# ScalarE prologue of the second (Strassen-style) product: preparing the first x operand halves before the steady-state loop

A Trainium2 kernel in raw Bass, reviewed for correctness before it was run.

## The reference

~~~python
import numpy as np
import jax
import jax.numpy as jnp
def _softmax(x, axis=-1):
    return jax.nn.softmax(x, axis=axis)
def _gelu(x):
    return jax.nn.gelu(x, approximate=True)
def _silu(x):
    return jax.nn.silu(x)
def _sigmoid(x):
    return jax.nn.sigmoid(x)
def _layernorm(x, axis=-1, eps=1e-05):
    m = jnp.mean(x, axis=axis, keepdims=True)
    v = jnp.var(x, axis=axis, keepdims=True)
    return (x - m) / jnp.sqrt(v + eps)
def _scatter_add(tgt, idx, src, axis=0):
    return tgt.at[idx].add(src)
def _segment_sum(src, seg, n):
    return jax.ops.segment_sum(src, seg, n)
kernel_name = 'mk_cond_resid_d2_seqx_r2_b19722'
def setup_inputs(seed: int=0):
    np.random.seed(seed)
    _w = jnp.asarray
    def _rec_inputs():
        import jax
        import jax.numpy as jnp
        _rk = jax.random.key(seed)
        x = -0.000125 + 0.9999 * jax.random.normal(jax.random.fold_in(_rk, 1), (8, 512, 2048), jnp.float32)
        _lenS = 512 - jax.random.randint(jax.random.fold_in(_rk, 7), (8,), 0, max(1, 512 // 4) + 1, jnp.int32)
        _lenS2 = 512 - jax.random.randint(jax.random.fold_in(_rk, 8), (8,), 0, max(1, 512 // 4) + 1, jnp.int32)
        itok_B_3_7 = jax.random.randint(jax.random.fold_in(_rk, 11), (8,), 3, 8, jnp.int32)
        itok_B_0_23 = jax.random.randint(jax.random.fold_in(_rk, 12), (8,), 0, 24, jnp.int32)
        return (x, itok_B_3_7, itok_B_0_23)
    x, itok_B_3_7, itok_B_0_23 = _rec_inputs()
    def _L0_cond_setup():
        import jax, jax.numpy as jnp
        import numpy as np
        MAX_LORAS, OUT, IN = (8, 2048, 2048)
        B, S = (4, 1024)
        key = jax.random.key(seed)
        k1, k2, k3 = jax.random.split(key, 3)
        x = jax.random.normal(k1, (B, S, IN), dtype=jnp.float32)
        weight = jax.random.normal(k2, (MAX_LORAS, OUT, IN), dtype=jnp.float32) * 0.02
        adapter_ids = jax.random.randint(k3, (B,), 0, MAX_LORAS, dtype=jnp.int32)
        return {'x': x, 'weight': weight, 'adapter_ids': adapter_ids}
    _L0_cond_all = _L0_cond_setup()
    _L0_cond_in = {k: v for k, v in _L0_cond_all.items() if k in ('weight',)}
    del _L0_cond_all
    def _L1_cond_setup():
        import jax, jax.numpy as jnp
        import numpy as np
        R = 16
        ALPHA = 32
        SCALING = ALPHA / R
        SLOTS = 32
        IN_F = 2048
        OUT_F = 2048
        B, T = (8, 512)
        key = jax.random.key(seed)
        k1, k2, k3, k4, k5, k6 = jax.random.split(key, 6)
        x = jax.random.normal(k1, (B, T, IN_F), dtype=jnp.float32)
        adapter_mapping = jax.random.randint(k2, (B,), 0, SLOTS, dtype=jnp.int32)
        W = jax.random.normal(k3, (OUT_F, IN_F), dtype=jnp.float32) * 0.02
        b = jax.random.normal(k4, (OUT_F,), dtype=jnp.float32) * 0.02
        lora_As = jax.random.normal(k5, (SLOTS, IN_F, R), dtype=jnp.float32) * 0.02
        lora_Bs = jax.random.normal(k6, (SLOTS, R, OUT_F), dtype=jnp.float32) * 0.02
        return {'x': x, 'adapter_mapping': adapter_mapping, 'W': W, 'b': b, 'lora_As': lora_As, 'lora_Bs': lora_Bs}
    _L1_cond_all = _L1_cond_setup()
    _L1_cond_in = {k: v for k, v in _L1_cond_all.items() if k in ('W', 'b', 'lora_As', 'lora_Bs')}
    del _L1_cond_all
    return {'x': x, 'itok_B_3_7': itok_B_3_7, 'itok_B_0_23': itok_B_0_23, 'L0_cond_weight': _L0_cond_in['weight'], 'L1_cond_W': _L1_cond_in['W'], 'L1_cond_b': _L1_cond_in['b'], 'L1_cond_lora_As': _L1_cond_in['lora_As'], 'L1_cond_lora_Bs': _L1_cond_in['lora_Bs']}
def reference(x, itok_B_3_7, itok_B_0_23, L0_cond_weight, L1_cond_W, L1_cond_b, L1_cond_lora_As, L1_cond_lora_Bs):
    import jax
    import jax.numpy as jnp
    def _L0_cond_ref(x, weight, adapter_ids):
        import jax, jax.numpy as jnp
        import numpy as np
        MAX_LORAS, OUT, IN = (8, 2048, 2048)
        B, S = (4, 1024)
        w = weight[adapter_ids]
        return jnp.einsum('bsi,boi->bso', x, w)
    def _L1_cond_ref(x, adapter_mapping, W, b, lora_As, lora_Bs):
        import jax, jax.numpy as jnp
        import numpy as np
        R = 16
        ALPHA = 32
        SCALING = ALPHA / R
        SLOTS = 32
        IN_F = 2048
        OUT_F = 2048
        B, T = (8, 512)
        base_out = jnp.einsum('bti,oi->bto', x, W) + b
        A = lora_As[adapter_mapping]
        Bm = lora_Bs[adapter_mapping]
        lora_h = jnp.einsum('bti,bir->btr', x, A)
        lora_out = jnp.einsum('btr,bro->bto', lora_h, Bm)
        return base_out + lora_out * SCALING
    x = x + _L0_cond_ref(x, L0_cond_weight, itok_B_3_7)
    x = x + _L1_cond_ref(x, itok_B_0_23, L1_cond_W, L1_cond_b, L1_cond_lora_As, L1_cond_lora_Bs)
    return x
_drawn_inputs = setup_inputs
def setup_inputs(seed=0):
    import zlib
    import numpy as np
    out = dict(_drawn_inputs(seed))
    spreads = {}
    factors = {'L1_cond_b': 5.385}
    for name, (base, spread) in spreads.items():
        noise = np.random.default_rng([zlib.crc32(name.encode()), seed]).standard_normal(out[name].shape)
        drawn = base * np.exp(spread * noise) if base else spread * noise
        out[name] = jnp.asarray(drawn.astype(out[name].dtype))
    for name, factor in factors.items():
        out[name] = (out[name] * factor).astype(out[name].dtype)
    return out
~~~

## The kernel before

This version read memory that it had not written, or went out of bounds:

~~~text
RuntimeError: Attempt to read data for sbuf tensor xc1 (id: 45) accessed memory that's potentially conflicting with
  - x_raw (line 84, 
~~~

~~~python
from contextlib import ExitStack
import concourse.bass as bass
from concourse import mybir
P = 128
F32 = mybir.dt.float32
F32R = mybir.dt.float32r
I32 = mybir.dt.int32
ALU = mybir.AluOpType
ACT = mybir.ActivationFunctionType
LORA_SCALING = 32.0 / 16.0
A_SUM = [(2, 0, ALU.subtract), (1, 3, ALU.subtract), (0, 3, ALU.add), (2, 3, ALU.add), (0, None, None),
         (0, 1, ALU.add), (3, None, None)]
S6, S7, S1, S3, S4 = range(5)
B_SUM = [S6, S7, S1, None, S3, None, S4]
B_PLAIN = [None, None, None, 0, None, 3, None]
INTO = [((3, 1),), ((0, 1),), ((0, 1), (3, 1)), ((2, 1), (3, -1)), ((1, 1), (3, 1)), ((0, -1), (1, 1)),
        ((0, -1), (2, -1))]
FIRST = [1, 4, 3, 0]
LAST = [6, 5, 6, 4]
BEGINS = [(S1, S4, S6), (S3,), (S7,), ()]
ADDS = [(), (S6,), (), (S1, S7)]
SUBTRACTS = [(), (), (S4,), (S3,)]
INNER = 7
IN_X = [True, False, True, False, True, True, False]
BEGIN = [True, True, False, False, False, False, True]
INNER_INTO = [0, 3, 1, 1, 3, 2, 0]
INNER_FIRST = [0, 2, 5, 1]
INNER_LAST = [6, 3, 5, 4]
PLACE = [0, 0, 0, 3, 1, 0, 2]
BANK_BEFORE = [2, 2, 2, 2, 2, 1, 3]
HAS_SUM = [False, True, True, False, True, True, False]
LOW_RANK = {(0, 4): 0, (0, 5): 4, (1, 4): 8, (1, 5): 12, (2, 0): 16, (2, 4): 20, (2, 5): 24, (3, 0): 28,
            (3, 4): 32, (3, 5): 36, (4, 4): 40, (4, 5): 44, (5, 0): 48, (5, 4): 52, (5, 5): 56, (6, 0): 60}
LOW_RANK_OF = [(3, 0), (1, 0), (1, 1), (3, 1), (0, 0), (2, 0), (2, 1), (0, 1)]
def build(nc, xT, ids0, ids1, w0T, w1T, bias, lora_a, lora_b, yT):
    NB, XC, _, KX, TOK = xT.shape
    ADAPTERS, NT, _, KT, _ = w0T.shape
    SLOTS, _, _, R = lora_a.shape
    HALF = KT // 2
    PARTS = 2
    KP = KT // PARTS
    NG = P // (2 * R)
    TILES = NB * NT
    Q = NT // 4
    OUTER = len(A_SUM)
    PER_GROUP = OUTER * INNER
    SEQ = (NB // 4) * PER_GROUP
    UNITS = OUTER * Q
    WL = 5
    BM = 3
    SPLITS = 2
    LOW = 4 * Q * 4
    def scratch(name, shape):
        return nc.dram_tensor(name, shape, F32, kind="Internal").ap()
    x1s = scratch("x1s", (NB, NT, P, TOK))
    xss = scratch("xss", (NB // 4, 5, 2, HALF, P, TOK))
    w1s = scratch("w1s", (PER_GROUP, Q, P, Q, P))
    hs = scratch("hs", (NB, P, TOK))
    bs = scratch("bs", (NB, 2, P, HALF * P))
    def x1_writes(n):
        quad = n % NT // HALF * 2 + n // NT % 4 // 2
        return 1 + len(BEGINS[quad] + ADDS[quad] + SUBTRACTS[quad])
    def x1_stores(n):
        return sum(x1_writes(i) for i in range(n % 2, n + 1, 2))
    def xc_sums(until):
        return sum(HAS_SUM[s % INNER] for s in range(until))
    def low_rank_tile(s):
        outer, j = divmod(s, INNER)
        first = LOW_RANK.get((outer % OUTER, j))
        return None if first is None else outer // OUTER * LOW + first
    def low_rank_place(i):
        group, e = divmod(i, LOW)
        quad, right = LOW_RANK_OF[e // HALF]
        row, m = divmod(e % HALF, Q)
        return group * 4 + quad % 2 * 2 + right, quad // 2 * HALF + e % HALF, quad, row * 2 + right, m
    with ExitStack() as ctx:
        def sem(name):
            return ctx.enter_context(nc.semaphore(name))
        bias_sb = ctx.enter_context(nc.sbuf_tensor("bias_sb", [P, NT], F32))
        ids_sb = ctx.enter_context(nc.sbuf_tensor("ids_sb", [1, 2, NB], I32))
        banks = [ctx.enter_context(nc.psum_tensor(f"bank{i}", [P, TOK], F32)) for i in range(8)]
        with ExitStack() as first:
            def sb1(name, shape, dt=F32):
                return first.enter_context(nc.sbuf_tensor(name, shape, dt))
            q_raw = [sb1(f"q_raw{i}", [P, 2, HALF, P]) for i in range(3)]
            sb1("q_rest", [P, 1920])
            x_raw = sb1("x_raw", [P, KT, TOK])
            w_raw = [sb1(f"w_raw{s}", [P, KT, P]) for s in range(2)]
            w_hi = [sb1("w_hi0", [P, KT, P], F32R)]
            x_hi = sb1("x_hi", [P, KT, TOK], F32R)
            x_lo = sb1("x_lo", [P, KT, TOK], F32R)
            w_hi.append(sb1("w_hi1", [P, KT, P], F32R))
            w_lo = [sb1(f"w_lo{s}", [P, KT, P], F32R) for s in range(2)]
            x1_raw = [sb1(f"x1_raw{s}", [P, TOK]) for s in range(2)]
            x1_hi = [sb1(f"x1_hi{s}", [P, TOK], F32R) for s in range(2)]
            x1_lo = [sb1(f"x1_lo{s}", [P, TOK], F32R) for s in range(2)]
            x1_neg = [sb1(f"x1_neg{s}", [P, TOK]) for s in range(2)]
            h_mix = sb1("h_mix", [P, TOK], F32R)
            a_raw = sb1("a_raw", [P, KT, R])
            a_mix = sb1("a_mix", [P, KT, NG, 2 * R], F32R)
            b_raw = sb1("b_raw", [P, HALF * P])
            b_mix = sb1("b_mix", [P, HALF * P], F32R)
        sums = banks[0:2]
        h_sum = banks[2]
        with ExitStack() as second:
            def sb2(name, shape, dt=F32):
                return second.enter_context(nc.sbuf_tensor(name, shape, dt))
            wl = [sb2(f"wl{i}", [P, 2, Q, P], F32R) for i in range(WL)]
            xq = [sb2("xq0", [P, Q, TOK])]
            hm = sb2("hm", [P, TOK], F32R)
            bm = [sb2(f"bm{i}", [P, P], F32R) for i in range(BM)]
            xc = [sb2(f"xc{i}", [P, 2, Q, TOK], F32R) for i in range(2)]
            xq.append(sb2("xq1", [P, Q, TOK]))
            xq3 = sb2("xq3", [P, Q, TOK])
            xq.append(sb2("xq2", [P, Q, TOK]))
            xq.append(xq3)
            c3 = sb2("c3", [P, 4, Q, TOK])
            c0 = sb2("c0", [P, 4, Q, TOK])
            c2 = sb2("c2", [P, 4, Q, TOK])
            c1 = sb2("c1", [P, 4, Q, TOK])
            c_sum = [c0, c1, c2, c3]
        bank_y, bank_x = banks[0:4], banks[4:8]
        ids_loaded = sem("ids_loaded")
        bias_loaded = sem("bias_loaded")
        w_loaded = [[sem(f"w_loaded{s}_{part}") for part in range(PARTS)] for s in range(2)]
        w_hi_done = sem("w_hi_done")
        w_ready = sem("w_ready")
        x_first = [sem(f"x_first{c}") for c in range(XC)]
        x_loaded = [sem(f"x_loaded{c}") for c in range(XC)]
        x_hi_done = sem("x_hi_done")
        x_ready = sem("x_ready")
        x_free = sem("x_free")
        tile_done = sem("tile_done")
        x1_sum = sem("x1_sum")
        x1_hi_done = sem("x1_hi_done")
        x1_neg_done = sem("x1_neg_done")
        x1_ready = sem("x1_ready")
        x1_stored = [sem(f"x1_stored{s}") for s in range(2)]
        a_loaded = sem("a_loaded")
        a_hi_done = sem("a_hi_done")
        a_ready = sem("a_ready")
        b_loaded = sem("b_loaded")
        b_hi_done = sem("b_hi_done")
        b_ready = sem("b_ready")
        h_part = sem("h_part")
        h_done = sem("h_done")
        h_hi_done = sem("h_hi_done")
        h_ready = sem("h_ready")
        h_stored = sem("h_stored")
        b_stored = sem("b_stored")
        q_loaded = [sem(f"q_loaded{i}") for i in range(3)]
        q_added = sem("q_added")
        q_stored = sem("q_stored")
        xq_loaded = [sem(f"xq_loaded{i}") for i in range(4)]
        wl_loaded = [sem(f"wl_loaded{i}") for i in range(WL)]
        wl_hi_done = sem("wl_hi_done")
        wl_ready = sem("wl_ready")
        hm_loaded = sem("hm_loaded")
        bm_loaded = [sem(f"bm_loaded{i}") for i in range(BM)]
        low_rank_done = sem("low_rank_done")
        low_rank_added = sem("low_rank_added")
        c_loaded = [[sem(f"c_loaded{q}_{i}") for i in range(4)] for q in range(4)]
        y_stored = [[sem(f"y_stored{q}_{i}") for i in range(4)] for q in range(4)]
        term_done = sem("term_done")
        xc_hi_done = sem("xc_hi_done")
        xc_ready = sem("xc_ready")
        acc_done = sem("acc_done")
        acc_free = sem("acc_free")
        def unit_quads(u):
            return [quad for quad in A_SUM[u // Q][:2] if quad is not None]
        def q_sum_count(u, step):
            return sum(len(unit_quads(i)) - 1 + 4 for i in range(u)) + (step > 0) * (len(unit_quads(u)) - 1) + (
                0, 0, 2, 3, 4)[step]
        def q_load_count(u, buf):
            return sum((v + i) % 3 == buf for v in range(u + 1) for i in range(len(unit_quads(v))))
        def piece(u, which):
            return q_raw[u % 3][:, which // 2, which % 2 * Q:(which % 2 + 1) * Q]
        q_store = [[(0, 0), (6, 1), (5, 3)], [(1, 3), (4, 2)], [(2, 0)], [(3, 1)]]
        Q_STORES = [3, 5, 6, 7]
        block = ctx.enter_context(nc.Block())
        @block.sync
        def _(sp):
            sp.dma_start(ids_sb[:, 0, :], ids0).then_inc(ids_loaded, 16)
            sp.dma_start(ids_sb[:, 1, :], ids1).then_inc(ids_loaded, 16)
            for c in range(2):
                sp.dma_start(x_raw[:, c * KX:(c + 1) * KX], xT[0, c]).then_inc(x_first[c], 16)
            sp.dma_start(bias_sb[:], bias).then_inc(bias_loaded, 16)
            sp.wait_ge(ids_loaded, 32)
            for b in range(NB):
                adapter = sp.value_load(ids_sb[0:1, 0, b:b + 1], min_val=0, max_val=ADAPTERS - 1)
                for t in range(NT):
                    n = b * NT + t
                    s = n % 2
                    if n >= 2:
                        sp.wait_ge(w_ready, (n - 1) * PARTS)
                    for part in range(PARTS):
                        ks = slice(part * KP, (part + 1) * KP)
                        sp.dma_start(w_raw[s][:, ks], w0T[bass.ds(adapter, 1), t, :, ks]
                                     .rearrange("a p k o -> (a p) k o")).then_inc(w_loaded[s][part], 16)
            def load_bm(i):
                b, o = low_rank_place(i)[0:2]
                sp.dma_start(bm[i % BM][:].bitcast(F32), bs[b, o // HALF, :, o % HALF * P:(o % HALF + 1) * P]
                             ).then_inc(bm_loaded[i % BM], 16)
            def load_hm(i):
                sp.dma_start(hm[:].bitcast(F32), hs[low_rank_place(i)[0]]).then_inc(hm_loaded, 16)
            sp.wait_ge(q_stored, UNITS * INNER * 16)
            for s in range(SEQ):
                for m in range(Q):
                    n = s * Q + m
                    if n >= WL:
                        sp.wait_ge(acc_done, n - WL + 1)
                    sp.dma_start(wl[n % WL][:, 1].bitcast(F32), w1s[s % PER_GROUP, m]).then_inc(wl_loaded[n % WL], 16)
                    if n == WL:
                        sp.wait_ge(b_stored, NB * 2 * 16)
                        for i in range(BM):
                            load_bm(i)
                        load_hm(0)
                    old = low_rank_tile((n - WL) // Q) if n >= WL else None
                    if old is not None:
                        i = old + (n - WL) % Q
                        sp.wait_ge(low_rank_done, i + 1)
                        if i + BM < 2 * LOW:
                            load_bm(i + BM)
                        if (i + 1) % NT == 0 and i + 1 < 2 * LOW:
                            sp.wait_ge(h_stored, NB * 16)
                            load_hm(i + 1)
        @block.gpsimd
        def _(pool):
            def load_x(b, c):
                pool.dma_start(x_raw[:, c * KX:(c + 1) * KX], xT[b, c]).then_inc(x_loaded[c], 16)
            def load_a(b):
                slot = pool.value_load(ids_sb[0:1, 1, b:b + 1], min_val=0, max_val=SLOTS - 1)
                pool.dma_start(a_raw[:], lora_a[bass.ds(slot, 1)]
                               .rearrange("s p k r -> (s p) k r")).then_inc(a_loaded, 16)
            def load_b(b, half):
                if 2 * b + half > 0:
                    pool.wait_ge(b_ready, 2 * b + half)
                slot = pool.value_load(ids_sb[0:1, 1, b:b + 1], min_val=0, max_val=SLOTS - 1)
                for copy in range(P // R):
                    pool.dma_start(b_raw[copy * R:(copy + 1) * R, :],
                                   lora_b[bass.ds(slot, 1), :, half * HALF * P:(half + 1) * HALF * P]
                                   .rearrange("s r n -> (s r) n")).then_inc(b_loaded, 16)
            def store_b(b, half):
                pool.wait_ge(b_ready, 2 * b + half + 1)
                pool.dma_start(bs[b, half], b_mix[:].bitcast(F32)).then_inc(b_stored, 16)
            def store_h(b):
                pool.wait_ge(h_ready, (b + 1) * (NG // 2))
                pool.dma_start(hs[b], h_mix[:].bitcast(F32)).then_inc(h_stored, 16)
            def load_q(u):
                for i, quad in enumerate(unit_quads(u)):
                    buf = (u + i) % 3
                    for row in range(2):
                        tile = quad // 2 * HALF + row * Q + u % Q
                        ks = slice(quad % 2 * HALF, quad % 2 * HALF + HALF)
                        pool.dma_start(q_raw[buf][:, row], w1T[tile, :, ks]).then_inc(q_loaded[buf], 16)
            def store_q(u, step):
                if step == 0:
                    pool.wait_ge(q_loaded[u % 3], q_load_count(u, u % 3) * 2 * 16)
                pool.wait_ge(q_added, q_sum_count(u, step + 1))
                for j, which in q_store[step]:
                    pool.dma_start(w1s[u // Q * INNER + j, u % Q], piece(u, which)).then_inc(q_stored, 16)
            def load_xq(outer, q):
                group, o = divmod(outer, OUTER)
                row, right = q // 2 * Q, q % 2
                if B_SUM[o] is None:
                    source = x1s[group * 4 + B_PLAIN[o] % 2 * 2 + right,
                                 B_PLAIN[o] // 2 * HALF + row:B_PLAIN[o] // 2 * HALF + row + Q]
                else:
                    source = xss[group, B_SUM[o], right, row:row + Q]
                pool.dma_start(xq[q][:], source.rearrange("t p n -> p t n")).then_inc(xq_loaded[q], 16)
            def place_of(group, quad, i):
                return group * 4 + quad % 2 * 2 + i % 2, quad // 2 * HALF + i // 2 * Q
            def load_c(group, quad, i):
                b, t = place_of(group, quad, i)
                pool.dma_start(c_sum[quad][:, i], x1s[b, t:t + Q].rearrange("t p n -> p t n")
                               ).then_inc(c_loaded[quad][i], 16)
            def wl_lo(n):
                pool.wait_ge(wl_hi_done, n + 1)
                w = wl[n % WL]
                pool.tensor_tensor(w[:, 1], w[:, 1].bitcast(F32), w[:, 0].bitcast(F32), ALU.subtract
                                   ).then_inc(wl_ready, 1)
            def add_terms(s, h):
                if s >= SEQ or not HAS_SUM[s % INNER]:
                    return
                j, loads = s % INNER, (s // INNER + 1) * 16
                ks = slice(h * (Q // SPLITS), (h + 1) * (Q // SPLITS))
                into = xq[PLACE[j]][:, ks]
                if j == 1:
                    pool.wait_ge(xq_loaded[1], loads)
                    pool.wait_ge(xc_ready, (s - 1) * SPLITS + h + 1)
                    pool.tensor_tensor(into, xq[1][:, ks], into, ALU.subtract).then_inc(term_done, 1)
                if j in (2, 4):
                    pool.wait_ge(xq_loaded[3], loads)
                    pool.wait_ge(xc_ready, (s - 1) * SPLITS + h + 1)
                    pool.tensor_tensor(into, xq[3][:, ks], into, ALU.subtract).then_inc(term_done, 1)
                if j == 5:
                    pool.wait_ge(xq_loaded[2], loads)
                    pool.tensor_tensor(into, xq[2][:, ks], into, ALU.subtract).then_inc(term_done, 1)
            for c in range(2, XC):
                pool.dma_start(x_raw[:, c * KX:(c + 1) * KX], xT[0, c]).then_inc(x_first[c], 16)
            pool.wait_ge(ids_loaded, 32)
            load_a(0)
            load_q(0)
            negatives = 0
            for b in range(NB):
                for t in range(NT):
                    n = b * NT + t
                    s = n % 2
                    quad = t // HALF * 2 + b % 4 // 2
                    pool.wait_ge(x1_sum, n + 1)
                    pool.dma_start(x1s[b, t], x1_raw[s][:]).then_inc(x1_stored[s], 16)
                    for i in BEGINS[quad]:
                        pool.dma_start(xss[b // 4, i, b % 2, t % HALF], x1_raw[s][:]).then_inc(x1_stored[s], 16)
                    for i in ADDS[quad]:
                        pool.dma_start(xss[b // 4, i, b % 2, t % HALF], x1_raw[s][:],
                                       accum_op=ALU.add).then_inc(x1_stored[s], 16)
                    for i in SUBTRACTS[quad]:
                        negatives += 1
                        pool.wait_ge(x1_neg_done, negatives)
                        pool.dma_start(xss[b // 4, i, b % 2, t % HALF], x1_neg[s][:],
                                       accum_op=ALU.add).then_inc(x1_stored[s], 16)
                    if b < NB - 1 and t % KX == KX - 1:
                        load_x(b + 1, t // KX)
                    if t in (0, 6):
                        load_b(b, t // 6)
                    if t in (4, 10):
                        store_b(b, t // 10)
                    if t == 3 and b < NB - 1:
                        pool.wait_ge(a_ready, (b + 1) * NG)
                        load_a(b + 1)
                    if t == 1 and b > 0:
                        store_h(b - 1)
                    if n < UNITS * 4:
                        u, step = divmod(n, 4)
                        store_q(u, step)
                        if step == 1 and u + 1 < UNITS:
                            pool.wait_ge(q_stored, u * INNER * 16)
                            load_q(u + 1)
                    if n == TILES - 11:
                        pool.wait_ge(q_stored, UNITS * INNER * 16)
                        load_xq(0, 0)
                    if n == TILES - 2:
                        pool.wait_ge(w_ready, TILES * PARTS)
                        load_xq(0, 1)
                        load_xq(0, 3)
                        pool.wait_ge(tile_done, TILES - 1)
                        load_xq(0, 2)
                        for i in range(3):
                            wl_lo(i)
            pool.wait_ge(tile_done, TILES)
            for i in (0, 3, 1, 2):
                load_c(0, 3, i)
            for h in range(SPLITS):
                add_terms(1, h)
            for n in range(3, SEQ * Q + 13):
                if n < SEQ * Q:
                    wl_lo(n)
                s, step = divmod(n - 4, Q)
                outer, j = divmod(s, INNER)
                if step == 1:
                    add_terms(s + 2, 0)
                if step == 3:
                    add_terms(s + 2, 1)
                    if 0 <= outer < SEQ // INNER - 1 and j in (3, 4, 5):
                        pool.wait_ge(xc_ready, (s + 2) * SPLITS)
                        for q in ((1, 3), (0,), (2,))[j - 3]:
                            load_xq(outer + 1, q)
                if n == 5:
                    for i in (0, 3, 1, 2):
                        load_c(0, 0, i)
                if n == 8:
                    store_h(NB - 1)
                    pool.wait_ge(h_stored, NB * 16)
                    pool.wait_ge(b_stored, NB * 2 * 16)
                    for i in range(2):
                        pool.wait_ge(x1_stored[i], x1_stores(TILES - 2 + i) * 16)
                if n in (9, 13):
                    for i in (0, 2, 1, 3):
                        load_c(0, (1, 2)[n // 13], i)
                if step == 1 and s >= 1:
                    for done, load in ((s - 1, False), (s - 3, True)):
                        if not 0 <= done < SEQ:
                            continue
                        done_outer, done_j = divmod(done, INNER)
                        group, o = divmod(done_outer, OUTER)
                        i = INNER_INTO[done_j]
                        for quad, _ in INTO[o]:
                            if LAST[quad] == o and INNER_LAST[i] == done_j:
                                b, t = place_of(group, quad, i)
                                if load and group == 0:
                                    pool.wait_ge(y_stored[quad][i], 16)
                                    load_c(1, quad, i)
                                if not load and done < SEQ - 1:
                                    pool.wait_ge(acc_free, (done + 1) * Q)
                                    pool.dma_start(yT[b, t:t + Q].rearrange("t p n -> p t n"), c_sum[quad][:, i]
                                                   ).then_inc(y_stored[quad][i], 16)
                                if not load and done == SEQ - 1:
                                    for m in range(Q):
                                        pool.wait_ge(acc_free, done * Q + m + 1)
                                        pool.dma_start(yT[b, t + m], c_sum[quad][:, i, m]
                                                       ).then_inc(y_stored[quad][i], 16)
            for quad in range(4):
                for i in range(4):
                    last = LAST[quad] == OUTER - 1 and INNER_LAST[i] == INNER - 1
                    pool.wait_ge(y_stored[quad][i], (1 + (Q if last else 1)) * 16)
        @block.scalar
        def _(act):
            def w_hi_part(n, part):
                s = n % 2
                act.wait_ge(w_loaded[s][part], (n // 2 + 1) * 16)
                ks = slice(part * KP, (part + 1) * KP)
                act.activation(w_hi[s][:, ks], w_raw[s][:, ks], ACT.Copy).then_inc(w_hi_done, 1)
            def x_hi_part(b, c):
                if b == 0:
                    act.wait_ge(x_first[c], 16)
                else:
                    act.wait_ge(x_loaded[c], b * 16)
                act.activation(x_hi[:, c * KX:(c + 1) * KX, :], x_raw[:, c * KX:(c + 1) * KX, :],
                               ACT.Copy).then_inc(x_hi_done, 1)
            def a_hi(b):
                act.wait_ge(a_loaded, (b + 1) * 16)
                for g in range(NG):
                    act.activation(a_mix[:, :, g, 0:R], a_raw[:], ACT.Copy).then_inc(a_hi_done, 1)
            def h_hi(b):
                act.wait_ge(h_done, b + 1)
                if b > 0:
                    act.wait_ge(h_stored, b * 16)
                act.activation(h_mix[:], h_sum[:], ACT.Copy).then_inc(h_hi_done, 1)
            def b_hi(b, half):
                act.wait_ge(b_loaded, (2 * b + half + 1) * 16 * (P // R))
                if b + half > 0:
                    act.wait_ge(b_stored, (2 * b + half) * 16)
                act.activation(b_mix[:], b_raw[:], ACT.Copy, scale=LORA_SCALING).then_inc(b_hi_done, 1)
            def x1_hi_part(n):
                s = n % 2
                act.wait_ge(x1_sum, n + 1)
                if n >= 2:
                    old_b, old_t = divmod(n - 2, NT)
                    if old_t < NT - 1:
                        act.wait_ge(h_part, old_b * (NT - 1) + old_t + 1)
                    else:
                        act.wait_ge(h_done, old_b + 1)
                act.activation(x1_hi[s][:], x1_raw[s][:], ACT.Copy).then_inc(x1_hi_done, 1)
                if n % NT >= HALF:
                    act.wait_ge(x1_stored[s], x1_stores(n - 2) * 16)
                    act.activation(x1_neg[s][:], x1_raw[s][:], ACT.Copy, scale=-1.0).then_inc(x1_neg_done, 1)
            def wl_hi(n):
                act.wait_ge(wl_loaded[n % WL], (n // WL + 1) * 16)
                if n >= WL:
                    act.wait_ge(acc_done, n - WL + 1)
                act.activation(wl[n % WL][:, 0], wl[n % WL][:, 1].bitcast(F32), ACT.Copy).then_inc(wl_hi_done, 1)
            def xc_hi(s, h):
                ks = slice(h * (Q // SPLITS), (h + 1) * (Q // SPLITS))
                place = PLACE[s % INNER]
                if s >= 2:
                    act.wait_ge(acc_done, (s - 1) * Q)
                if HAS_SUM[s % INNER]:
                    act.wait_ge(term_done, xc_sums(s) * SPLITS + h + 1)
                else:
                    act.wait_ge(xq_loaded[place], (s // INNER + 1) * 16)
                act.activation(xc[s % 2][:, 0, ks], xq[place][:, ks], ACT.Copy).then_inc(xc_hi_done, 1)
            for c in range(XC):
                if c % (XC // 2) == 0:
                    w_hi_part(0, c // (XC // 2))
                x_hi_part(0, c)
            for part in range(PARTS):
                w_hi_part(1, part)
            a_hi(0)
            for b in range(NB):
                for t in range(NT):
                    n = b * NT + t
                    if t == NT - 1 and b < NB - 1:
                        for c in range(XC - 1):
                            act.wait_ge(x_free, b * (XC - 1) + c + 1)
                            x_hi_part(b + 1, c)
                    act.wait_ge(tile_done, n + 1)
                    if n + 2 < TILES:
                        for part in range(PARTS):
                            w_hi_part(n + 2, part)
                    x1_hi_part(n)
                    if t == NT - 1 and b < NB - 1:
                        x_hi_part(b + 1, XC - 1)
                    if t == 0 and b > 0:
                        h_hi(b - 1)
                        a_hi(b)
                    if t in (2, 8):
                        b_hi(b, t // 8)
                    if n == TILES - 4:
                        act.wait_ge(x1_sum, TILES - HALF)
                        for h in range(SPLITS):
                            xc_hi(0, h)
                    if n == TILES - 2:
                        for i in range(3):
                            wl_hi(i)
            act.wait_ge(x1_sum, TILES)
            for n in range(3, SEQ * Q):
                s, m = divmod(n, Q)
                wl_hi(n)
                if m >= 2 and s + 1 < SEQ:
                    xc_hi(s + 1, m - 2)
                if n == 4:
                    h_hi(NB - 1)
        @block.vector
        def _(dve):
            def w_lo_part(n, part):
                s = n % 2
                ks = slice(part * KP, (part + 1) * KP)
                dve.wait_ge(w_hi_done, n * PARTS + part + 1)
                dve.tensor_tensor(w_lo[s][:, ks], w_raw[s][:, ks], w_hi[s][:, ks].bitcast(F32),
                                  ALU.subtract).then_inc(w_ready, 1)
            def x_lo_part(b, c):
                ks = slice(c * KX, (c + 1) * KX)
                dve.wait_ge(x_hi_done, b * XC + c + 1)
                dve.tensor_tensor(x_lo[:, ks, :], x_raw[:, ks, :], x_hi[:, ks, :].bitcast(F32),
                                  ALU.subtract).then_inc(x_ready, 1)
            def a_lo(b):
                for g in range(NG):
                    dve.wait_ge(a_hi_done, b * NG + g + 1)
                    dve.tensor_tensor(a_mix[:, :, g, R:2 * R], a_raw[:], a_mix[:, :, g, 0:R].bitcast(F32),
                                      ALU.subtract).then_inc(a_ready, 1)
            def h_lo(b):
                dve.wait_ge(h_hi_done, b + 1)
                for g in range(1, NG, 2):
                    rows = slice(g * 2 * R, (g + 1) * 2 * R)
                    dve.tensor_tensor(h_mix[rows, :], h_sum[rows, :], h_mix[rows, :].bitcast(F32),
                                      ALU.subtract).then_inc(h_ready, 1)
            def b_lo(b, half):
                dve.wait_ge(b_hi_done, 2 * b + half + 1)
                dve.scalar_tensor_tensor(out=b_mix[P // 2:P, :], in0=b_raw[P // 2:P, :], scalar=LORA_SCALING,
                                         in1=b_mix[P // 2:P, :].bitcast(F32), op0=ALU.mult,
                                         op1=ALU.subtract).then_inc(b_ready, 1)
            def add_low_rank(i, bank):
                b, o, quad, inner, m = low_rank_place(i)
                dve.wait_ge(low_rank_done, i + 1)
                dve.wait_ge(c_loaded[quad][inner], (i // LOW + 1) * 16)
                tile = c_sum[quad][:, inner, m]
                dve.scalar_tensor_tensor(out=tile, in0=bank[:], scalar=bias_sb[:, o:o + 1], in1=tile, op0=ALU.add,
                                         op1=ALU.add).then_inc(low_rank_added, 1)
            def sum_q(u, step):
                a = [piece(u, which) for which in range(4)]
                if step == 0:
                    dve.wait_ge(q_loaded[u % 3], q_load_count(u, u % 3) * 2 * 16)
                    if len(unit_quads(u)) > 1:
                        other = (u + 1) % 3
                        dve.wait_ge(q_loaded[other], q_load_count(u, other) * 2 * 16)
                        dve.tensor_tensor(q_raw[u % 3][:], q_raw[u % 3][:], q_raw[other][:], A_SUM[u // Q][2]
                                          ).then_inc(q_added, 1)
                if step == 1:
                    dve.wait_ge(q_added, q_sum_count(u, 1))
                    dve.wait_ge(q_stored, (u * INNER + Q_STORES[0]) * 16)
                    dve.tensor_tensor(a[3], a[3], a[2], ALU.add).then_inc(q_added, 1)
                    dve.wait_ge(q_added, q_sum_count(u, 1) + 1)
                    dve.tensor_tensor(a[2], a[0], a[2], ALU.subtract).then_inc(q_added, 1)
                if step == 2:
                    dve.wait_ge(q_added, q_sum_count(u, 2))
                    dve.tensor_tensor(a[0], a[3], a[0], ALU.subtract).then_inc(q_added, 1)
                if step == 3:
                    dve.wait_ge(q_added, q_sum_count(u, 3))
                    dve.tensor_tensor(a[1], a[1], a[0], ALU.subtract).then_inc(q_added, 1)
            def xc_lo(s, h):
                if s >= SEQ:
                    return
                ks = slice(h * (Q // SPLITS), (h + 1) * (Q // SPLITS))
                dve.wait_ge(xc_hi_done, s * SPLITS + h + 1)
                dve.tensor_tensor(xc[s % 2][:, 1, ks], xq[PLACE[s % INNER]][:, ks], xc[s % 2][:, 0, ks].bitcast(F32),
                                  ALU.subtract).then_inc(xc_ready, 1)
            for c in range(XC):
                if c % (XC // 2) == 0:
                    w_lo_part(0, c // (XC // 2))
                x_lo_part(0, c)
            for part in range(PARTS):
                w_lo_part(1, part)
            a_lo(0)
            dve.wait_ge(bias_loaded, 16)
            for b in range(NB):
                for t in range(NT):
                    n = b * NT + t
                    s = n % 2
                    if t == NT - 1 and b < NB - 1:
                        for c in range(XC - 1):
                            x_lo_part(b + 1, c)
                    dve.wait_ge(tile_done, n + 1)
                    if n >= 2:
                        dve.wait_ge(x1_stored[s], x1_stores(n - 2) * 16)
                    dve.tensor_tensor(x1_raw[s][:], sums[s][:], x_raw[:, t, :], ALU.add).then_inc(x1_sum, 1)
                    if n + 2 < TILES:
                        for part in range(PARTS):
                            w_lo_part(n + 2, part)
                    dve.wait_ge(x1_hi_done, n + 1)
                    dve.tensor_tensor(x1_lo[s][:], x1_raw[s][:], x1_hi[s][:].bitcast(F32),
                                      ALU.subtract).then_inc(x1_ready, 1)
                    if t == NT - 1 and b < NB - 1:
                        x_lo_part(b + 1, XC - 1)
                    if t == 0 and b > 0:
                        h_lo(b - 1)
                        a_lo(b)
                    if t in (2, 8):
                        b_lo(b, t // 8)
                    if n < UNITS * 4:
                        sum_q(n // 4, n % 4)
                    if n == TILES - 4:
                        for h in range(SPLITS):
                            xc_lo(0, h)
            for h in range(SPLITS):
                xc_lo(1, h)
            for s in range(SEQ):
                outer, j = divmod(s, INNER)
                group, o = divmod(outer, OUTER)
                i = INNER_INTO[j]
                bank = bank_x if IN_X[j] else bank_y
                first_low = low_rank_tile(s)
                for m in range(Q):
                    dve.wait_ge(acc_done, s * Q + m + 1)
                    if s > 0:
                        dve.wait_ge(acc_free, (s - 1) * Q + m + 1)
                    for quad, sign in INTO[o]:
                        tile = c_sum[quad][:, i, m]
                        if m == 0 and FIRST[quad] == o and INNER_FIRST[i] == j:
                            dve.wait_ge(c_loaded[quad][i], (group + 1) * 16)
                        if sign > 0:
                            op = dve.tensor_tensor(tile, bank[m][:], tile, ALU.add)
                        else:
                            op = dve.tensor_tensor(tile, tile, bank[m][:], ALU.subtract)
                    op.then_inc(acc_free, 1)
                    if first_low is not None:
                        add_low_rank(first_low + m, bank_y[m])
                    if s == 0 and m == 1:
                        h_lo(NB - 1)
                    if s > 0 and m in (1, 2):
                        xc_lo(s + 1, m - 1)
        @block.tensor
        def _(pe):
            def add_h(n):
                b, t, s = n // NT, n % NT, n % 2
                pe.wait_ge(x1_ready, n + 1)
                if t == 0:
                    pe.wait_ge(a_ready, (b + 1) * NG)
                    if b > 0:
                        pe.wait_ge(h_ready, b * (NG // 2))
                a_k = a_mix[:, t, :, :].rearrange("p q r -> p (q r)")
                pe.matmul(h_sum[:], a_k, x1_hi[s][:], start=(t == 0), stop=False)
                mm = pe.matmul(h_sum[:], a_k, x1_lo[s][:], start=False, stop=(t == NT - 1))
                mm.then_inc(h_done if t == NT - 1 else h_part, 1)
            for b in range(NB):
                for t in range(NT):
                    n = b * NT + t
                    s = n % 2
                    if n >= 2:
                        pe.wait_ge(x1_sum, n - 1)
                    for k in range(KT):
                        if k % KP == 0:
                            pe.wait_ge(w_ready, n * PARTS + k // KP + 1)
                        if t == 0 and k % KX == 0:
                            pe.wait_ge(x_ready, b * XC + k // KX + 1)
                        pe.matmul(sums[s][:], w_hi[s][:, k, :], x_hi[:, k, :], start=(k == 0), stop=False)
                        pe.matmul(sums[s][:], w_hi[s][:, k, :], x_lo[:, k, :], start=False, stop=False)
                        mm = pe.matmul(sums[s][:], w_lo[s][:, k, :], x_hi[:, k, :], start=False,
                                       stop=(k == KT - 1))
                        if k == KT - 1:
                            mm.then_inc(tile_done, 1)
                        elif t == NT - 1 and k % KX == KX - 1:
                            mm.then_inc(x_free, 1)
                    if n > 0:
                        add_h(n - 1)
            for s in range(SEQ):
                outer, j = divmod(s, INNER)
                bank = bank_x if IN_X[j] else bank_y
                first_low, before = low_rank_tile(s), low_rank_tile(s - 1)
                for m in range(Q):
                    n = s * Q + m
                    w, x = wl[n % WL], xc[s % 2]
                    if s >= BANK_BEFORE[j]:
                        pe.wait_ge(acc_free, (s - BANK_BEFORE[j]) * Q + m + 1)
                    if s == 1 and m == 0:
                        pe.wait_ge(h_ready, NB * (NG // 2))
                    if j in (1, 6) and before is not None:
                        pe.wait_ge(low_rank_added, before + m + 1)
                    pe.wait_ge(wl_ready, n + 1)
                    for k in range(Q):
                        if m == 0 and k % (Q // SPLITS) == 0:
                            pe.wait_ge(xc_ready, s * SPLITS + k // (Q // SPLITS) + 1)
                        pe.matmul(bank[m][:], w[:, 0, k, :], x[:, 0, k, :], start=(k == 0 and BEGIN[j]), stop=False,
                                  skip_group_check=not BEGIN[j])
                        pe.matmul(bank[m][:], w[:, 0, k, :], x[:, 1, k, :], start=False, stop=False,
                                  skip_group_check=not BEGIN[j])
                        mm = pe.matmul(bank[m][:], w[:, 1, k, :], x[:, 0, k, :], start=False,
                                       stop=(k == Q - 1), skip_group_check=not BEGIN[j])
                    mm.then_inc(acc_done, 1)
                    if n == 0:
                        add_h(TILES - 1)
                    if first_low is not None:
                        i = first_low + m
                        if j == 5:
                            pe.wait_ge(low_rank_added, before + m + 1)
                        elif s > 0:
                            pe.wait_ge(acc_free, (s - 1) * Q + m + 1)
                        pe.wait_ge(hm_loaded, (i // NT + 1) * 16)
                        pe.wait_ge(bm_loaded[i % BM], (i // BM + 1) * 16)
                        pe.matmul(bank_y[m][:], bm[i % BM][:], hm[:], start=True, stop=True
                                  ).then_inc(low_rank_done, 1)
def kernel(x, itok_B_3_7, itok_B_0_23, L0_cond_weight, L1_cond_W, L1_cond_b, L1_cond_lora_As, L1_cond_lora_Bs):
    import numpy as np
    import concourse.bacc as bacc
    from concourse.bass_utils import run_bass_kernel_spmd
    nb, tok, d = x.shape
    nt, kt, kx = d // P, d // P, 2
    c = np.ascontiguousarray
    arrays = {
        "xT": c(x.reshape(nb, tok, kt // kx, kx, P).transpose(0, 2, 4, 3, 1)),
        "ids0": c(itok_B_3_7.reshape(1, nb)),
        "ids1": c(itok_B_0_23.reshape(1, nb)),
        "w0T": c(L0_cond_weight.reshape(-1, nt, P, kt, P).transpose(0, 1, 4, 3, 2)),
        "w1T": c(L1_cond_W.reshape(nt, P, kt, P).transpose(0, 3, 2, 1)),
        "bias": c(L1_cond_b.reshape(nt, P).T),
        "lora_a": c(L1_cond_lora_As.reshape(-1, kt, P, L1_cond_lora_As.shape[2]).transpose(0, 2, 1, 3)),
        "lora_b": c(L1_cond_lora_Bs),
    }
    nc = bacc.Bacc("TRN2", target_bir_lowering=False, num_devices=1, dynamic_dma_scratch_size=8192)
    args = [nc.dram_tensor(name, a.shape, mybir.dt.from_np(a.dtype), kind="ExternalInput").ap()
            for name, a in arrays.items()]
    yT = nc.dram_tensor("yT", (nb, nt, P, tok), F32, kind="ExternalOutput").ap()
    build(nc, *args, yT)
    r = run_bass_kernel_spmd(nc, [arrays], core_ids=[0])
    return c(r.results[0]["yT"].reshape(nb, d, tok).transpose(0, 2, 1))
~~~

## The change

The second layer runs as two nested seven-product schemes with fp32 split into float32r high and low parts. ScalarE rounds the high parts, VectorE subtracts to get the low part of the x operand, GpSimd subtracts to get the low part of the weights and forms the operand sums in `xq`, and TensorE accumulates in PSUM. The steady-state loop prepares operand `s + 1` during step `s`, but it starts at `n = 3`, so only half 1 of operand 1 falls inside it. The change issues half 0 of operand 1 just before the loop, so that `xc1` is fully written before VectorE and TensorE read it.

~~~diff
--- before.py
+++ after.py
@@ -492,8 +492,9 @@
                     if n == TILES - 2:
                         for i in range(3):
                             wl_hi(i)
             act.wait_ge(x1_sum, TILES)
+            xc_hi(1, 0)
             for n in range(3, SEQ * Q):
                 s, m = divmod(n, Q)
                 wl_hi(n)
                 if m >= 2 and s + 1 < SEQ:
~~~

## The check

The check is the build for the chip, then a run in the instruction-level simulator with its race detector on. The run must end, and the outputs must be finite and agree with the reference within bounds. The ways it can end:

A. it passes
B. a data race: two accesses to the same memory (SBUF, PSUM or DRAM) that nothing orders, a PSUM bank conflict among them
C. a semaphore race: a wait that different increments can meet, or an increment or clear that is not ordered with a wait and can change what the wait sees
D. deadlock or hang: instructions wait on each other for ever, whether the build finds the cycle, the simulator stops, or the run times out
E. NaN or inf turns up in an output or on the way
F. wrong values: finite, but they differ from the reference by more than the check allows
G. a read of memory that was never written or still holds another tile's data, or an access out of bounds
H. the build refuses the kernel: no space, an operand or instruction that the hardware rules do not allow, or a check of the builder such as low-precision accumulation
I. the chip stops the program with an error

## The review, before the run

Sizes: NT = KT = 16, Q = 4, SEQ = 98, TILES = 128, SPLITS = 2.

**The changed line.** ScalarE at `n = 3` has `s, m = 0, 3` and runs `xc_hi(1, 1)`. Nothing ran `xc_hi(1, 0)`, which explains the old read of `xc1`. The new call waits for `term_done >= 1` and writes `xc[1][:, 0, 0:2]`. `xc_hi_done` then reaches 3 and 4 in the order that `xc_lo(1, 0)` and `xc_lo(1, 1)` expect. `xc1` lies over `x_raw` tiles 8 to 15, and `act.wait_ge(x1_sum, TILES)` covers their last reads. No cycle appears: `add_terms(1, 0)` needs only `xq_loaded[1]` and `xc_ready >= 1`, both earlier.

**Checked and found safe.**
- SBUF: the second layout ends near 220,800 bytes per partition, below 224 KiB less the 8 KiB scratch.
- `wl` lies over `q_raw`, guarded by the full `q_stored` count. `xq1` and `xq3` lie over `w_raw`, guarded by `w_ready`. `xq2` lies over `w_hi0`, guarded by `tile_done >= TILES - 1`.
- `c1` covers `h_mix`. It is loaded at `n == 9`, after `store_h(NB - 1)` and its wait at `n == 8`.
- PSUM: each `BANK_BEFORE` entry names the previous product step on the same bank group. Low-rank tiles use `bank_y` only after `acc_free` or `low_rank_added`.
- At `s = 1` the `h_ready` wait protects `h_sum`, and `add_h(TILES - 1)` has already waited for `x1_ready`.
- `load_hm(0)` reads `hs[2]`. `h_hi(6)` waited for six `h_stored` completions, and the chain through `acc_done` carries that to SP.
- `LOW_RANK` tiles ascend, and `hm` changes every 16 tiles with the batch.

**GpSimd prologue against its loop.** The prologue runs `for h in range(SPLITS): add_terms(1, h)`, so both halves are done. The loop is `for n in range(3, SEQ * Q + 13)` with `s, step = divmod(n - 4, Q)`. At `n = 3` this is `divmod(-1, 4) = (-1, 3)`. The branch `if step == 3: add_terms(s + 2, 1)` therefore calls `add_terms(1, 1)` a second time. The guard rejects only `s >= SEQ` or a false `HAS_SUM`, and `HAS_SUM[1]` is true.

The repeated instruction is `pool.tensor_tensor(into, xq[1][:, ks], into, ALU.subtract)` with `into = xq[0][:, 2:4]`. Its waits are `xq_loaded[1] >= 16` and `xc_ready >= 2`. Both were already met and say nothing about operand 1's readers.

Those readers are:
- ScalarE in `xc_hi(1, 1)`, released by `term_done >= 2`, which the first pass supplies.
- VectorE in `xc_lo(1, 1)`, released by `xc_hi_done >= 4`.

Neither is ordered with the second write. The only tie is `wl_lo(3)`, which waits for `wl_hi(3)`, and ScalarE issues that before `xc_hi(1, 1)`.

By the rates in the Trainium skill's "GPSIMD Engine Reference", the 512-element two-input `wl_lo(3)` takes about 1.1 µs. That is roughly the time ScalarE needs for its 1024 elements. The second write then lands while VectorE reads the same bytes for about 1.2 µs.

The old kernel would have stopped in `xc_lo(1, 0)` just before this write, so its error could hide it.

**Consequences if undetected.** `xq1 - (xq1 - xq0)` restores `xq0`, so the high and low parts of operand 1 disagree and step 2 starts from the wrong half. The extra increment makes `term_done` one too high. `xc_hi(2, 0)`, which waits for 3, can then pass before `add_terms(2, 0)`: a second unordered pair on `xq[0]`.

`term_done` has one in-order incrementer, so a data race is the likelier report than a semaphore race.

**Least trusted place:** the GpSimd loop's first trip, `n = 3`, which repeats `add_terms(1, 1)`.

Chances: A 2%, B 83%, C 3%, D 2%, E 1%, F 6%, G 2%, H 0.5%, I 0.5%.

Forecast: B

## The result

The version failed with a data race.

~~~text
RaceCondition: Single-core race (core 0)
READ(xq0) without proper synchronization with prior op WRITE(xq0) which is Pool instruction #979, but this READ is only synchronized with Pool instructions through #978.
Prior Instruction I-4307 :  PL TensorTensor wait:S[xc_ready]>=2 out=[dt.float32@xq0_set+1024:[[2048, 128], [1, 1024]]] in=[dt.float32@xq1_set+1024:[[2048, 128], [1, 1024]], dt.float32@xq0_set+1024:[[2048, 128], [1, 1024]]] op=AluOpType.subtract  update:S[term_done]++1
Current Instruction I-4312 :  PL TensorTensor wait:S[xc_ready]>=2 out=[dt.float32@xq0_set+1024:[[2048, 128], [1, 1024]]] in=[dt.float32@xq1_set+1024:[[2048, 128], [1, 1024]], dt.float32@xq0_set+1024:[[2048, 128], [1, 1024]]] op=AluOpType.subtract  update:S[term_done]++1
~~~

## The repair

A later version passed the same check. Against the failing version:

~~~diff
--- before.py
+++ after.py
@@ -359,9 +359,9 @@
                 outer, j = divmod(s, INNER)
                 if step == 1:
                     add_terms(s + 2, 0)
-                if step == 3:
+                if step == 3 and s >= 0:
                     add_terms(s + 2, 1)
-                    if 0 <= outer < SEQ // INNER - 1 and j in (3, 4, 5):
+                    if outer < SEQ // INNER - 1 and j in (3, 4, 5):
                         pool.wait_ge(xc_ready, (s + 2) * SPLITS)
                         for q in ((1, 3), (0,), (2,))[j - 3]:
                             load_xq(outer + 1, q)
@@ -624,6 +624,7 @@
                             op = dve.tensor_tensor(tile, tile, bank[m][:], ALU.subtract)
                     op.then_inc(acc_free, 1)
                     if first_low is not None:
+                        dve.wait_ge(acc_free, s * Q + m + 1)
                         add_low_rank(first_low + m, bank_y[m])
                     if s == 0 and m == 1:
                         h_lo(NB - 1)
~~~

## Which parts matter

Each of these was run through the same check:

- only the part of the repair at lines 362 to 364 (from `if step == 3:`) of the failing version: failed with a data race ("RaceCondition: Single-core race (core 0) / READ(c3) without proper synchronization with prior op WRITE(c3) which is DVE instruction #809, but this READ is only synchronized with DVE instructions through #806. / Prior Instruction I-10636 : DVE TensorTensor wait:S[c_loaded3_2]>=16 out=[dt.float32@c3_set+4096:[[8192, 128], [1, 512]]] in=[dt.float32@bank4_set:[[512, 128], [1, 512]], dt.float32@c3_set+4096:[[8192, 128], [1, 512]]] op=AluOpType.add  update:S[acc_free]++1")
- only the part of the repair at lines 627 to 627 (from `add_low_rank(first_low + m, bank_y[m])`) of the failing version: failed with a data race, as before

## Why

The line that the change adds, `xc_hi(1, 0)`, is right, and the repair keeps it. The fault sits in GpSimd code that the change does not touch.

The GpSimd prologue runs `for h in range(SPLITS): add_terms(1, h)`, so both halves of operand 1 are formed. The loop then begins with `for n in range(3, SEQ * Q + 13)`. It first issues `wl_lo(3)` and then computes `s, step = divmod(n - 4, Q)`. For `n = 3` and Q = 4 this is `divmod(-1, 4) = (-1, 3)`. The branch `if step == 3: add_terms(s + 2, 1)` therefore calls `add_terms(1, 1)` a second time.

The message shows this twin. I-4307 and I-4312 are the same subtract, with the same wait `S[xc_ready]>=2`, on `xq0_set+1024`. TOK is 512, so 1024 elements is the start of half 1. The second instruction reads and overwrites what the first wrote, and its wait was already met before the first ran.

The phrase "only synchronized with Pool instructions through #978" fits the code. Between the twins, `wl_lo(3)` waits for `wl_hi_done`. ScalarE issues `xc_hi(1, 0)`, which waits for `term_done >= 1`, before `wl_hi(3)`. That chain orders GpSimd after `add_terms(1, 0)` but not after the first `add_terms(1, 1)`, which is #979. That #978 is `add_terms(1, 0)` is inferred from this chain.

The repeat also does wrong arithmetic. It turns `xq1 - xq0` back into `xq0`, up to rounding. At s = 2, `add_terms` uses that place again, so it would subtract the wrong term. It also leaves `term_done` one too high, so `xc_hi(2, 0)`, which waits for 3, could pass before `add_terms(2, 0)`.

`if step == 3 and s >= 0:` drops the repeated call, which is a cure. A wait between the two calls might quiet the report but would keep the double subtraction (not run). Dropping `0 <=` from the inner test is tidying, because `s >= 0` already makes `outer >= 0`.

That part alone still fails, with a second and independent race on VectorE. In its loop, `op` writes a tile of `c_sum`, and `add_low_rank` then reads a tile of `c_sum` as `in1`. The waits in `add_low_rank` are on `low_rank_done` and `c_loaded`, and neither follows from that `op`.

The first collision can be counted out. At s = 5 (outer 0, j = 5), `INNER_INTO[5]` is 2 and `INTO[0]` is quad 3, so `op` at m = 0 adds bank4 into `c3[:, 2, 0]`. That is element offset 2 * 2048 = 4096, as printed. `LOW_RANK[(0, 5)]` is 4, and `low_rank_place(4)` gives quad 3, inner 2, m 0, which is the same tile.

TensorE's step 5 waits for `xc_ready` up to `xc_lo(5, 1)`. Counting back, #809 is this `op`, #808 and #807 are the low-rank add and `op` of s = 4, m = 3, and #806 is `xc_lo(5, 1)`. So `low_rank_done` orders VectorE only through #806.

The line `dve.wait_ge(acc_free, s * Q + m + 1)` waits for exactly that `op`, since `acc_free` rises once per (s, m). It is a true ordering. Alone it leaves the first race, as the run shows. Both parts are needed.

The runs do not show whether the values would have been judged wrong, because the detector stopped first.

## On a chip

The repeated subtraction, if it reads what the first one wrote, would leave a wrong operand half for s = 2 however the other engines are timed, which follows from the code; the reported GpSimd pair itself works on the same partitions, while the Trainium skill's "GPSIMD Engine Reference" describes stale reads only across different Q7 cores. The second race is a same-engine read after write: the skill's "VectorE: DVE Perf Modes" page measured stale data when a VectorE instruction reads the tail of a tile that the one just before it wrote, with no semaphore between. `add_low_rank` reads the whole tile, a case that page gives no measurement for. No chip run is shown for this kernel.

## The review in hindsight

The letter and the place were right. The deciding step was to evaluate the untouched loop at its first trip: "At `n = 3` this is `divmod(-1, 4) = (-1, 3)`", followed by checking that no guard rejects the call.

The pair named was not the one reported. The review says of ScalarE and VectorE that "Neither is ordered with the second write", which the waits in the code bear out, and adds a timing estimate for the overlap. It never compared the two GpSimd instructions with each other. The second reads what the first wrote, and its wait `xc_ready >= 2` is older than both, so no timing was needed.

The second race was missed. "Low-rank tiles use `bank_y` only after `acc_free` or `low_rank_added`" checks the PSUM bank but not the SBUF tile that `add_low_rank` also reads. Putting s = 5 through `INNER_INTO`, `INTO` and `low_rank_place` would have shown `op` and `add_low_rank` on the same `c3` tile with no wait for `op` between them.

## What to carry to other kernels

When a prologue does the early trips of a software pipeline, evaluate the loop's index arithmetic at its first trips, negative `divmod` results included, and check that no work is done twice. In hand-synchronised code, treat a read after a write on VectorE, ScalarE or GpSimd as if two engines made them: it needs a wait that proves that very write complete, or an explicit drain, not a wait that was already met. For an accumulate in place, check the ordering of the SBUF tile as well as that of the PSUM bank. When a fix lets a run get further, expect code that was never reached to hold faults of its own.
